# A change to a kernel

A Trainium2 kernel in raw Bass. Each change is traced through the code before it is run; then its result is given, and at the end why.

## The inputs

From the reference program:

~~~python
kernel_name = 'mk_seq_postln_d1_jaxref_r4_d4c86f'
_drawn_inputs = setup_inputs
def setup_inputs(seed: int=0):
    np.random.seed(seed)
    _w = jnp.asarray
    def _L0_attn_setup():
        import jax, jax.numpy as jnp
        import numpy as np
        B, T, D = (2, 512, 1024)
        H = 32
        HKV = 1
        HD = D // H
        key = jax.random.key(seed)
        ks = jax.random.split(key, 9)
        s = lambda fan_in: 1.0 / np.sqrt(fan_in)
        return {'x': jax.random.normal(ks[0], (B, T, D), dtype=jnp.float32), 'wq_w': jax.random.normal(ks[1], (H * HD, D), dtype=jnp.float32) * s(D), 'wq_b': jax.random.normal(ks[2], (H * HD,), dtype=jnp.float32) * 0.02, 'wk_w': jax.random.normal(ks[3], (HKV * HD, D), dtype=jnp.float32) * s(D), 'wk_b': jax.random.normal(ks[4], (HKV * HD,), dtype=jnp.float32) * 0.02, 'wv_w': jax.random.normal(ks[5], (HKV * HD, D), dtype=jnp.float32) * s(D), 'wv_b': jax.random.normal(ks[6], (HKV * HD,), dtype=jnp.float32) * 0.02, 'wo_w': jax.random.normal(ks[7], (D, H * HD), dtype=jnp.float32) * s(H * HD), 'wo_b': jax.random.normal(ks[8], (D,), dtype=jnp.float32) * 0.02}
    _L0_attn_in = _L0_attn_setup()
    def _L0_ffn_setup():
        import jax, jax.numpy as jnp
        import numpy as np
        FP8_MAX = 448.0
        EPS = 1e-12
        key = jax.random.key(seed)
        kx, kw = jax.random.split(key)
        x = jax.random.normal(kx, (8, 512, 1024), dtype=jnp.float32)
        weight = jax.random.normal(kw, (1024, 1024), dtype=jnp.float32) * 0.02
        return {'x': x, 'weight': weight}
    _L0_ffn_in = _L0_ffn_setup()
    _d = {'L0_attn_x': _L0_attn_in['x'], 'L0_attn_wq_w': _L0_attn_in['wq_w'], 'L0_attn_wq_b': _L0_attn_in['wq_b'], 'L0_attn_wk_w': _L0_attn_in['wk_w'], 'L0_attn_wk_b': _L0_attn_in['wk_b'], 'L0_attn_wv_w': _L0_attn_in['wv_w'], 'L0_attn_wv_b': _L0_attn_in['wv_b'], 'L0_attn_wo_w': _L0_attn_in['wo_w'], 'L0_attn_wo_b': _L0_attn_in['wo_b'], 'L0_ffn_weight': _L0_ffn_in['weight']}
    _x0 = _d['L0_attn_x']
    _d['L0_attn_x'] = jax.random.normal(jax.random.fold_in(jax.random.key(seed), 1), (2, 2048, 1024), dtype=_x0.dtype)
    del _x0
    return _d
def setup_inputs(seed=0):
    import zlib
    import numpy as np
    out = dict(_drawn_inputs(seed))
    spreads = {}
    factors = {'L0_attn_wq_b': 31.818, 'L0_attn_wk_b': 64.0, 'L0_attn_wo_b': 3.015}
    for name, (base, spread) in spreads.items():
        noise = np.random.default_rng([zlib.crc32(name.encode()), seed]).standard_normal(out[name].shape)
        drawn = base * np.exp(spread * noise) if base else spread * noise
        out[name] = jnp.asarray(drawn.astype(out[name].dtype))
    for name, factor in factors.items():
        out[name] = (out[name] * factor).astype(out[name].dtype)
    return out
~~~

## The kernel

This version passes the check below. Parts that the changes do not touch are left out, as marked.

~~~python
from contextlib import ExitStack
import concourse.bass as bass
from concourse import mybir
F32 = mybir.dt.float32
F32R = mybir.dt.float32r
BF16 = mybir.dt.bfloat16
I32 = mybir.dt.int32
ALU = mybir.AluOpType
ACT = mybir.ActivationFunctionType
AX = mybir.AxisListType
RMAX = bass.bass_isa.ReduceOp.max
P = 128
# ... lines 13 to 17 left out
def build(nc, x_t, x, w_qkv, b_qkv, w_o, b_o, w_f, out, B, T, H):
    D = x.shape[1]
    HD = D // H
    KT = D // P
    NB = 512
    TB = B * T // NB
    JB = T // NB
    QT = NB // P
    TT = T // P
    TILES = B * TT
    HG = P // HD
    G = H // HG
    MT = G + 1
# ... lines 31 to 39 left out
    NORMS = G // HG
    LN = 6
    LN2 = 6
    assert HG == 4 and NH == 2 and TB == KT and G == 2 * QT and JB % 2 == 0 and TT % 2 == 0 and TILES % 4 == 0
# ... lines 44 to 46 left out
    wf_sim_d = nc.dram_tensor("wf_sim_d", (P, KT, D), F32).ap()
    x1_d = nc.dram_tensor("x1_d", (TILES, P, D), F32).ap()
    x_tiles = x.rearrange("(n p) d -> n p d", p=P)
    x_pairs = x.rearrange("(n i p) d -> n i p d", i=2, p=P)
    xb_d = nc.dram_tensor("xb_d", (TILES, P, D), F32).ap()
    xb_pairs = xb_d.rearrange("(n i) p d -> n i p d", i=2)
    out_tiles = out.rearrange("(n p) d -> n p d", p=P)
    ctx = ExitStack()
    def sem(name):
        return ctx.enter_context(nc.semaphore(name))
    with ctx:
# ... lines 58 to 60 left out
        amax_x = sb("amax_x", [P, TILES])
        amax_w = sb("amax_w", [P, KT])
        small = sb("small", [P, 32])
# ... lines 64 to 71 left out
        with ExitStack() as s:
            w_hi = sb("w_hi", [P, MT, KT, P], F32R, s)
            w_lo = sb("w_lo", [P, G, KT, P], F32R, s)
# ... lines 75 to 79 left out
            xt_raw = sb("xt_raw", [P, KT, NB], F32, s)
            xt_hi = sb("xt_hi", [P, 2, KT, NB], F32R, s)
# ... lines 82 to 86 left out
            bias = sb("bias", [P, MT], F32, s)
# ... lines 88 to 91 left out
            wf_tile = sb("wf_tile", [P, D], F32, s)
# ... lines 93 to 95 left out
            bo = sb("bo", [P, D], F32, s)
            x_row = sb("x_row", [P, 2, D], F32, s)
            zeros = x_row[:, 1, 0:NB]
            k_square = kv_sum[:].bitcast(BF16).rearrange("p (a n) -> p a n", n=NB)
            xt_lo = (xt_lo0, xt_lo1)
            wo_stage = xt_raw[:].rearrange("p (s a) n -> p s (a n)", s=4)
# ... lines 102 to 142 left out
            x1 = sb("x1", [P, 4, D], F32, s)
        bank = ctx.enter_context(nc.psum_tensor("bank", [P, 8, 512], F32))
        Y_BANK, DEN_BANK, KV_BANK = 7, 6, 6
        consts = sem("consts")
        passed = sem("passed")
        w_in = [sem("w_in0"), sem("w_in1")]
# ... lines 149 to 155 stand in the diff
        qkv_done = sem("qkv_done")
        raw_ready = sem("raw_ready")
        kv_upper = sem("kv_upper")
        kv_added = sem("kv_added")
        kv_copies = sem("kv_copies")
        sq_ready = sem("sq_ready")
# ... lines 162 to 175 left out
        bound_steps = sem("bound_steps")
# ... lines 177 to 190 left out
        bo_in = sem("bo_in")
        fixed = sem("fixed")
        x_row_in = [sem("x_row_in0"), sem("x_row_in1")]
        x_row_added = sem("x_row_added")
        xb_sent = [sem("xb_sent0"), sem("xb_sent1")]
# ... lines 196 to 217 left out
        piece_clip = sem("piece_clip")
        piece_sent = sem("piece_sent")
# ... lines 220 to 250 left out
        for n in range(len(groups)):
            at = (begins[n] + lengths[n] + 2) // 2
            den_at.append(max(at, den_at[-1] + 2) if n else at)
        group_of_den = {at: n for n, at in enumerate(den_at[:-1])}
# ... lines 255 to 259 left out
        LAST_A, LAST_B = TILES - 2, TILES - 1
        LAST_GROUP = len(groups) - 1
        WF_ORDER = (6, 7, 4, 5, 0, 1, 2, 3)
        def places(q):
# ... lines 264 to 267 left out
            elif p == len(pairs) - 2:
# ... lines 269 to 273 left out
            return [base + at for at in names]
        def at_place(name):
            return {places(q)[name]: q for q in range(TILES) if places(q)[name] < STEPS}
# ... lines 277 to 280 left out
        for q in range(LAST_A):
            at = places(q)
            for half, first, last in ((0, at[HALF0], at[HALF0_END]), (1, at[HALF1], at[HALF1_END])):
                for place in range(first // 2, last // 2 + 1):
                    fillers.setdefault(place, []).append((q, half, place - first // 2, (last - first) // 2 + 1))
# ... lines 286 to 288 left out
        def key_tile(s):
            n, t = steps[s]
            b, i = tiles[groups[n][0]]
            return b * TT + (i if t == 0 else t - 1)
        def attended(n):
            q, u = groups[n]
# ... lines 295 to 300 stand in the diff
        def one(ap):
            return ap.rearrange("p a n -> p (a n)")
        def flat(ap):
            return ap.rearrange("p k n -> p (k n)")
        block = ctx.enter_context(nc.Block())
        @block.sync
        def _(sp):
            sp.dma_start(bias[:], b_qkv).then_inc(b_in, 16)
            def load_w(m):
                if m >= 2:
# ... lines 311 to 366 stand in the diff
                q, u = groups[n]
                b, i = tiles[q]
                return b * JB + i // QT, slice(u * H // 2, (u + 1) * H // 2), slice(i % QT * P, (i % QT + 1) * P)
            def load_queries(n):
                tb, heads, cols = part_of(n)
                for rows, src in ((0, q_hi_h), (HD, q_lo_h), (2 * HD, q_hi_h)):
                    sp.dma_start(q_st[n % 3][rows:rows + HD].bitcast(F32), src[tb, :, heads, cols]).then_inc(q_in[n % 3], 16)
            def load_maxima(n):
                tb, heads, cols = part_of(n)
                sp.dma_start(q_st[n % 3][SR:SM].bitcast(F32), max_d[:, tb, heads, cols]).then_inc(q_in[n % 3], 16)
            for s in part_sent:
# ... lines 378 to 390 stand in the diff
            sp.sem_inc(project_over, 1)
            needed = sp.value_load(flag[0:1, 0:1], min_val=0, max_val=1)
            with sp.If(needed == 1):
                q_hi_m = q_hi_d.rearrange("t (h p) n -> h p t n", p=HD)
                q_lo_m = q_lo_d.rearrange("t (h p) n -> h p t n", p=HD)
                for s in part_sent:
                    sp.wait_ge(s, 32 * (TB * G // 2 + 1))
                with sp.Fori(0, B) as b:
                    blocks = bass.ds(b * JB, JB)
                    with sp.Fori(0, H // 2) as hp:
                        for r in range(2):
                            n = b * H + r + hp * 2
                            head = bass.ds(hp * 2 + r, 1)
# ... lines 404 to 413 left out
            sp.wait_ge(q_zeroed, 1)
            sp.sem_inc(q_in[0], 16)
            load_queries(1)
            load_maxima(1)
            sp.wait_ge(wo_cut, KT)
# ... lines 419 to 425 stand in the diff
            def store_row(q):
                sp.wait_ge(scaled, q + 1)
                sp.dma_start(x1_d[tile_row(q)], res[:, q % 2]).then_inc(x1_sent[q % 2], 16)
            for s in range(STEPS):
                if s < STEPS:
# ... lines 431 to 435 left out
                if s in row_at:
# ... lines 437 to 440 left out
                    sp.dma_start(res[:, q % 2], xb_d[tile_row(q)]).then_inc(res_in[q % 2], 16)
# ... lines 442 to 455 left out
            sp.wait_ge(x1_sent[1], 16 * (TILES // 2 - 1))
            sp.wait_ge(measured, LAST_B - 1)
            sp.dma_start(res[:, LAST_B % 2], xb_d[tile_row(LAST_B)]).then_inc(res_in[LAST_B % 2], 16)
# ... lines 459 to 468 left out
            for i in range(2):
                sp.wait_ge(x1_sent[i], 16 * (TILES // 2))
            with sp.Fori(1, TILES // 4) as i:
                for r in range(4):
                    sp.wait_ge(f_read, i * 4 + r + 1)
                    sp.dma_start(x1[:, r], x1_d[bass.ds(i * 4 + r, 1)].rearrange("a p d -> p (a d)")).then_inc(x1_in[r], 16)
            for i in range(2):
                sp.wait_ge(y_sent[i], 16 * (TILES // 2 + 1))
        @block.gpsimd
        def _(pool):
            pool.sem_inc(xt_cut, 2)
# ... lines 480 to 506 left out
            def inverse_deviation(moments, done, before):
                wait_apart(pool, done, before + (NH + 1))
                nc.gpsimd.tensor_scalar(moments[:, 1:2], moments[:, 1:2], LN_EPS, None, ALU.add).then_inc(done, 1)
                wait_apart(pool, done, before + (NH + 2))
                nc.gpsimd.tensor_tensor(moments[:, 2:3], moments[:, 1:2], exponent[:], ALU.pow).then_inc(done, 1)
# ... lines 512 to 551 stand in the diff
                nc.gpsimd.tensor_copy(keys[0:SR, blocks], kv[0:SR, blocks]).then_inc(k_hi_cut, 1)
            nc.gpsimd.memset(keys[SR:SM].bitcast(F32), -1.0).then_inc(fixed, 1)
            nc.gpsimd.memset(q_st[0][SR:SM].bitcast(F32), 0.0).then_inc(q_zeroed, 1)
            pool.wait_ge(q_zeroed, 1)
            pool.wait_ge(fixed, FIXED)
# ... lines 557 to 573 left out
            def clip(i, r):
# ... lines 575 to 577 left out
                nc.gpsimd.tensor_scalar(x_sim[:, r % 2], x1[:, r % 4], small[:, 14:15], FP8_MAX, ALU.mult, ALU.min).then_inc(sim_ready, 1)
                wait_apart(pool, sim_ready, n * 2 + 1)
                nc.gpsimd.tensor_scalar(x_sim[:, r % 2], x_sim[:, r % 2], -FP8_MAX, None, ALU.max).then_inc(sim_ready, 1)
            with pool.Fori(0, TILES // 4 - 1) as i:
# ... lines 582 to 584 left out
            i = TILES // 4 - 1
# ... lines 586 to 590 left out
        def _(act):
            act.sem_inc(raw_ready, 2)
            act.sem_inc(sq_ready, 2)
            act.sem_inc(p_done, 2)
            act.sem_inc(pv_moved, 2)
            for s in part_sent:
# ... lines 597 to 610 stand in the diff
                rows = slice(m * P, (m + 1) * P)
                act.dma_start(q_hi_d[bass.ds(tb, 1), rows].rearrange("a p n -> p (a n)"), part_hi[:, m % 2].bitcast(F32)).then_inc(part_sent[m % 2], 16)
                act.dma_start(q_lo_d[bass.ds(tb, 1), rows].rearrange("a p n -> p (a n)"), part_lo[:, m % 2].bitcast(F32)).then_inc(part_sent[m % 2], 16)
            def add_bias(tb, m, at):
                act.wait_ge(qkv_done, tb * MT + (at + 1 + 2 * MT))
                if m == G:
                    nc.scalar.activation(kv_sum[:], bank[2 * HD:P, KV_BANK], ACT.Copy).then_inc(kv_upper, 1)
                    act.wait_ge(kv_added, tb + 1)
                    for c in range(3):
                        nc.scalar.activation(one(kv[c * HD:(c + 1) * HD, bass.ds(tb, 1)]), kv_sum[0:HD], ACT.Identity, bias=bias[0:HD, G:MT]).then_inc(kv_copies, 1)
                    nc.scalar.activation(one(kv[SR:P, bass.ds(tb, 1)]), kv_sum[HD:2 * HD], ACT.Identity, bias=bias[HD:2 * HD, G:MT]).then_inc(kv_copies, 1)
                    act.wait_ge(kv_copies, tb * 4 + 4)
                    act.sem_inc(raw_ready, 1)
                else:
                    u = tb * G + m
                    act.wait_ge(lo_cut, u + 1)
# ... lines 627 to 637 stand in the diff
                    act.wait_ge(k_norm_done, tb - 1)
                nc.scalar.activation(k_square[0:HD, tb % 2], kv[0:HD, tb], ACT.Square).then_inc(k_sq, 1)
            def upper_wo(k):
                act.wait_ge(wo_in[k % 4], 16 * (k // 4 + 1))
                nc.scalar.activation(wo_hi[:, k], wo_stage[:, k % 4], ACT.Copy).then_inc(wo_hi_cut, 1)
            act.wait_ge(fixed, FIXED - 1)
            add_bias(TB - 1, G, 0)
            for m in range(G):
# ... lines 646 to 652 left out
            send(TB - 1, G - 1)
            upper_wo(G - 1)
            act.wait_ge(flag_ready, 1)
            needed = act.value_load(flag[0:1, 0:1], min_val=0, max_val=1)
            with act.If(needed == 1):
                act.sem_inc(m_sent, 32 * JB)
                with act.Fori(0, B) as b:
                    with act.Fori(0, H) as h:
                        act.wait_ge(m_lo_cut, b * H + h + 2)
                        for c, part in ((0, max_hi), (1, max_lo)):
                            for j in range(JB):
                                act.dma_start(max_d[c].rearrange("t h (q p) -> (t h) q p", p=P)[bass.ds(b * (JB * H) + j * H + h, 1)].rearrange("a q p -> (a q) p"),
                                              part[j * QT:(j + 1) * QT].bitcast(F32)).then_inc(m_sent, 16)
            def move(n):
# ... lines 667 to 670 left out
                nc.scalar.activation(attended(n), bank[:, 4 + n % 2], ACT.Copy).then_inc(pv_moved, 1)
            def upper_attended(q):
                act.wait_ge(att_ready, last_group[q] + 3)
                act.wait_ge(y_done, max(2 * q - 2, 0))
                nc.scalar.activation(att_hi[q % 2][:], att[:, q % TILES_KEPT], ACT.Copy).then_inc(att_hi_cut, 1)
# ... lines 676 to 678 left out
            for s in range(STEPS):
# ... lines 680 to 685 left out
                for n in moved_at.get(s, []):
                    if n == 0:
                        for sent in part_sent:
                            act.wait_ge(sent, 32 * (TB * G // 2 + 1))
# ... lines 690 to 694 left out
            def upper_wf(k):
                act.wait_ge(wf_in[k], 16)
                nc.scalar.activation(wf_hi[:, k], wf[:, k], ACT.Copy).then_inc(wf_hi_cut, 1)
# ... lines 698 to 707 left out
            def upper(r, n):
                act.wait_ge(t_done, n + 3)
                act.wait_ge(f_done, n + 1)
                nc.scalar.activation(xs_hi[:, r % 2].rearrange("p k n -> p (k n)"),
                                     bank[:, 2 * (r % 2):2 * (r % 2) + 2].rearrange("p k n -> p (k n)"), ACT.Copy).then_inc(t_hi, 1)
            def store(r, n):
                act.wait_ge(ln2, n * LN2 + 6)
                act.dma_start(out_tiles[bass.ds(n, 1)].rearrange("a p d -> p (a d)"), y2[:, r % 2]).then_inc(y_sent[r % 2], 16)
            upper(0, 0)
            with act.Fori(0, TILES // 4 - 1) as i:
# ... lines 718 to 720 left out
            i = TILES // 4 - 1
# ... lines 722 to 726 left out
        def _(dve):
# ... lines 728 to 732 left out
            def normalise(z, moments, done, before):
                dve.wait_ge(done, before + (NH + 3))
                nc.vector.tensor_scalar(z, z, moments[:, 0:1], moments[:, 2:3], ALU.subtract, ALU.mult).then_inc(done, 1)
            dve.sem_inc(wf_tile_read, 1)
            dve.sem_inc(norm_read, 2)
            dve.sem_inc(lo_cut, 2)
            dve.sem_inc(acc_done, SLOTS)
            dve.sem_inc(att_ready, 2)
            dve.sem_inc(t_lo, 2)
            dve.sem_inc(f_read, 4)
            dve.wait_ge(consts, 6)
            nc.vector.tensor_reduce(r_lower[:], ident[:].rearrange("p (a s i) -> p a s i", s=2, i=REPS // 2)[:, :, 1], AX.XY, ALU.add).then_inc(lower_rows, 1)
# ... lines 745 to 758 stand in the diff
                if m < G:
# ... lines 760 to 765 stand in the diff
            def measure_tile(k):
# ... lines 767 to 777 stand in the diff
                nc.vector.tensor_copy(part_hi[:, m % 2], raw[:, m % 2]).then_inc(hi_cut, 1)
                dve.wait_ge(hi_cut, u + 1)
# ... lines 780 to 799 stand in the diff
                dve.wait_ge(bound_steps, 3)
                nc.vector.reciprocal(small[:, 17:18], small[:, 13:14]).then_inc(bound_steps, 1)
# ... lines 802 to 819 stand in the diff
                nc.vector.reduce_sum(centre[0:SR, b:b + 1], centre_part[0:SR, b * JB:(b + 1) * JB], AX.X).then_inc(k_summed, 1)
                dve.wait_ge(k_summed, TB + 2 * b + 1)
                nc.vector.tensor_scalar(centre[0:SR, b:b + 1], centre[0:SR, b:b + 1], 1.0 / T, None, ALU.mult).then_inc(k_summed, 1)
                dve.wait_ge(k_summed, TB + 2 * b + 2)
                nc.vector.tensor_scalar(keys, keys, centre[0:SR, b:b + 1], None, ALU.subtract).then_inc(centred, 1)
            def lower_keys(pair):
                blocks = slice(2 * pair, 2 * pair + 2)
                dve.wait_ge(k_hi_cut, pair + 1)
                nc.vector.tensor_tensor(keys[2 * HD:SR, blocks], kv[2 * HD:SR, blocks], keys[2 * HD:SR, blocks].bitcast(F32), ALU.subtract).then_inc(k_lo_cut, 1)
            def key_norm(tb):
                dve.wait_ge(k_norm_done, tb + 1)
                nc.vector.reduce_max(norms[0:HD, tb, NORMS:NORMS + 1], bank[0:HD, 6 + tb % 2], AX.X).then_inc(k_norm_read, 1)
            def lower_wo(k):
                dve.wait_ge(wo_hi_cut, k + 1)
                nc.vector.tensor_tensor(wo_lo[:, k], wo_stage[:, k % 4], wo_hi[:, k].bitcast(F32), ALU.subtract).then_inc(wo_cut, 1)
# ... lines 835 to 841 stand in the diff
                    centre_keys(m)
                if m == 2:
                    dve.wait_ge(v_turned, 1)
                    nc.vector.tensor_copy(v_t[:].rearrange("p t q d -> p (t q d)"), bank[:, 4:6].rearrange("p a n -> p (a n)")).then_inc(v_copied, 1)
                if 3 <= m < 7:
# ... lines 847 to 850 left out
            nc.vector.tensor_reduce(small[0:HD, 1:2], one(norms[0:HD, :, NORMS:NORMS + 1]), AX.X, ALU.max).then_inc(bound_steps, 1)
            norm(TB - 1, 1)
            dve.wait_ge(norm_read, TB * NORMS + 2)
            nc.vector.tensor_reduce(small[:, 0:1], norms[:, :, 0:NORMS], AX.XY, ALU.max).then_inc(bound_steps, 1)
            dve.wait_ge(maxima_turned, 1)
            nc.vector.tensor_reduce(small[0:1, 3:5], bank[0:1, 5, 0:2 * P].rearrange("p (a n) -> p a n", n=P), AX.X, ALU.max).then_inc(bound_steps, 1)
            dve.wait_ge(bound_steps, 8)
            nc.vector.tensor_tensor(small[0:1, 6:7], small[0:1, 3:4], small[0:1, 4:5], ALU.mult).then_inc(bound_steps, 1)
            dve.wait_ge(bound_steps, 9)
            nc.vector.tensor_scalar(flag[0:1], small[0:1, 6:7], SAFE_NORMS, None, ALU.is_gt).then_inc(flag_ready, 1)
            lower_wo(G - 2)
# ... lines 862 to 866 left out
            with dve.If(needed == 1):
                dve.sem_inc(m_s_read, 2)
                dve.sem_inc(m_lo_cut, 1)
                dve.wait_ge(project_over, 1)
                with dve.Fori(0, B) as b:
                    with dve.Fori(0, H) as h:
                        n = b * H + h
                        for q in range(TT):
                            scores = bank[:, 4 * (q % 2):4 * (q % 2) + 4].rearrange("p a n -> p (a n)")[:, 0:(q + 1) * P]
                            dve.wait_ge(m_s_done, n * TT + (q + 1))
                            nc.vector.reduce_max(row_max[:, q:q + 1], scores, AX.X).then_inc(m_s_read, 1)
# ... lines 878 to 881 left out
                        nc.vector.tensor_tensor(max_lo[:], bank[0:TT, 0, 0:P], max_hi[:].bitcast(F32), ALU.subtract).then_inc(m_lo_cut, 1)
            def invert(n):
# ... lines 884 to 888 left out
                nc.vector.scalar_tensor_tensor(out=r_parts[:], in0=r_hi[:].bitcast(F32), scalar=r_lower[:], in1=r_den[:], op0=ALU.mult, op1=ALU.add).then_inc(den_read, 1)
# ... lines 890 to 893 left out
            def add_residual(q, half):
                cols = slice(half * 512, (half + 1) * 512)
                dve.wait_ge(y_done, 2 * q + half + 1)
                dve.wait_ge(res_in[q % 2], 16 * (q // 2 + 1))
                nc.vector.tensor_tensor(res[:, q % 2, cols], bank[:, y_bank(q, half)], res[:, q % 2, cols], ALU.add).then_inc(y_read, 1)
            def largest(q):
                dve.wait_ge(scaled, q + 1)
                nc.vector.tensor_reduce(amax_x[:, q:q + 1], res[:, q % 2], AX.X, ALU.max, apply_absolute_value=True).then_inc(measured, 1)
            def lower_attended(q):
                dve.wait_ge(att_hi_cut, q + 1)
                nc.vector.tensor_tensor(att_lo[q % 2][:], att[:, q % TILES_KEPT], att_hi[q % 2][:].bitcast(F32), ALU.subtract).then_inc(att_cut, 1)
            for s in range(STEPS):
                if s < STEPS:
# ... lines 907 to 913 left out
                    elif t == 1:
                        dve.wait_ge(masked, 2 * n + 2)
                        dve.wait_ge(p_done, 2 * s + 4)
                        nc.vector.tensor_tensor(acc[:, n % 2], prob[:, (s - 1) % SLOTS], new, ALU.add).then_inc(acc_done, 2)
                    elif t > 1:
                        dve.wait_ge(p_done, 2 * s + 4)
                        dve.wait_ge(acc_done, s + SLOTS)
                        nc.vector.tensor_tensor(acc[:, n % 2], acc[:, n % 2], new, ALU.add).then_inc(acc_done, 1)
# ... lines 922 to 937 left out
            def lower_wf(i):
                k = WF_ORDER[i]
                dve.wait_ge(wf_hi_cut, i + 1)
                nc.vector.tensor_tensor(wf_lo[:, k], wf[:, k], wf_hi[:, k].bitcast(F32), ALU.subtract).then_inc(wf_cut, 1)
# ... lines 942 to 963 left out
            dve.wait_ge(measured, TILES)
            nc.vector.tensor_reduce(small[:, 8:9], amax_x[:], AX.X, ALU.max).then_inc(scale_steps, 1)
            dve.wait_ge(g_turned, 1)
            nc.vector.reduce_max(small[0:1, 9:10], bank[0:1, 2, 0:P], AX.X).then_inc(scale_steps, 1)
            dve.wait_ge(g_all, 1)
            nc.vector.tensor_scalar(small[:, 12:13], bank[:, 3, 0:1], SCALE_EPS, None, ALU.max).then_inc(scale_steps, 1)
            dve.wait_ge(scale_steps, 3)
            nc.vector.reciprocal(small[:, 16:17], small[:, 12:13]).then_inc(scale_steps, 1)
            dve.wait_ge(scale_steps, 4)
            nc.vector.tensor_scalar(small[:, 14:15], small[:, 16:17], FP8_MAX, None, ALU.mult).then_inc(scale_steps, 1)
            dve.wait_ge(scale_steps, 5)
            dve.wait_ge(x1_in[0], 16)
            nc.vector.tensor_scalar(x_sim[:, 0], x1[:, 0], small[:, 14:15], FP8_MAX, ALU.mult, ALU.min).then_inc(sim_ready, 1)
            dve.wait_ge(sim_ready, 1)
            nc.vector.tensor_scalar(x_sim[:, 0], x_sim[:, 0], -FP8_MAX, None, ALU.max).then_inc(sim_ready, 1)
            nc.vector.tensor_tensor(small[:, 18:19], small[:, 14:15], small[:, 15:16], ALU.mult).then_inc(scale_steps, 1)
            dve.wait_ge(scale_steps, 6)
            nc.vector.reciprocal(small[:, 19:20], small[:, 18:19]).then_inc(scale_steps, 1)
            dve.wait_ge(x1_in[1], 16)
            nc.vector.tensor_scalar(x_sim[:, 1], x1[:, 1], small[:, 14:15], FP8_MAX, ALU.mult, ALU.min).then_inc(sim_ready, 1)
            dve.wait_ge(sim_ready, 3)
            nc.vector.tensor_scalar(x_sim[:, 1], x_sim[:, 1], -FP8_MAX, None, ALU.max).then_inc(sim_ready, 1)
            def lower(r, n):
                dve.wait_ge(t_hi, n + 1)
                dve.wait_ge(f_done, n + 1)
                nc.vector.tensor_tensor(xs_lo[:, r % 2].rearrange("p k n -> p (k n)"),
                                        bank[:, 2 * (r % 2):2 * (r % 2) + 2].rearrange("p k n -> p (k n)"),
                                        xs_hi[:, r % 2].rearrange("p k n -> p (k n)").bitcast(F32), ALU.subtract).then_inc(t_lo, 1)
            def finish(i, r, n):
# ... lines 993 to 996 left out
                nc.vector.scalar_tensor_tensor(out=z, in0=bank[:, 4 + 2 * s:4 + 2 * s + NH].rearrange("p a n -> p (a n)"), scalar=small[:, 19:20],
                                               in1=x1[:, r], op0=ALU.mult, op1=ALU.add).then_inc(f_read, 1)
# ... lines 999 to 1002 left out
            with dve.Fori(0, TILES // 4 - 1) as i:
# ... lines 1004 to 1006 left out
            i = TILES // 4 - 1
# ... lines 1008 to 1012 left out
        def _(pe):
            THREE = ((0, 0), (1, 0), (0, 1))
            pe.sem_inc(qkv_done, 2 * MT)
            pe.sem_inc(norm_done, 2)
            pe.sem_inc(s_done, 1)
            pe.sem_inc(pv_done, SLOTS)
            pe.sem_inc(den_done, 2)
            pe.sem_inc(t_done, 2)
            pe.sem_inc(f_done, 2)
            pe.wait_ge(consts, 8 + HG)
            def norm(tb, i):
                pe.wait_ge(sq_ready, tb * G + (HG * i + HG + 2))
                pe.wait_ge(norm_read, tb * NORMS + (i + 1))
                for j in range(HG):
                    last = nc.tensor.matmul(bank[j * HD:(j + 1) * HD, 2 + i], head_sum[:], sq[:, j], start=True, stop=True, skip_group_check=True)
                last.then_inc(norm_done, 1)
            def project_keys(tb, r):
                pe.wait_ge(w_cut, MT)
                pe.wait_ge(raw_ready, tb * MT + 2)
                pe.wait_ge(xt_cut, tb * 2 + 4)
                for k in range(KT):
                    nc.tensor.matmul(bank[:, KV_BANK], w_hi[:, G, k], xt_hi[:, r, k], start=(k == 0), stop=False, skip_group_check=True)
# ... lines 1035 to 1059 stand in the diff
            def turn_values():
                pe.wait_ge(raw_ready, (TB - 1) * MT + 3)
                for tt in range(TILES):
                    tb, q = tt // QT, tt % QT
                    last = nc.tensor.transpose(bank[:, 4 + tt // (TILES // 2), tt % (TILES // 2) * HD:(tt % (TILES // 2) + 1) * HD],
                                               kv[SR:P, tb, q * P:(q + 1) * P], ident[SR:P, SR:P])
# ... lines 1066 to 1072 left out
            for m in range(G):
                project(TB - 1, 1, m)
                if m == HG:
                    norm(TB - 1, 0)
# ... lines 1077 to 1081 left out
            norm(TB - 1, 1)
            pe.wait_ge(v_copied, 1)
            pe.wait_ge(bound_steps, 7)
            for c in range(2):
                last = nc.tensor.transpose(bank[0:1, 5, c * P:(c + 1) * P], small[:, c:c + 1], ident[:])
# ... lines 1087 to 1089 left out
            with pe.If(needed == 1):
                pe.sem_inc(m_turned, 2)
                with pe.Fori(0, B) as b:
                    with pe.Fori(0, H // 2) as hp:
                        for r in range(2):
                            n = b * H + r + hp * 2
                            pe.wait_ge(m_q_in[r], b * (48 * H // 2) + hp * 48 + 48)
                            for q in range(TT):
# ... lines 1098 to 1101 left out
                                for c in range(q // 4 + 1):
# ... lines 1103 to 1105 left out
                                    nc.tensor.matmul(dst[:, 0:width], queries, one(keys[0:SR, bass.ds(b * JB + c, 1), 0:width]), start=True, stop=not own)
# ... lines 1107 to 1114 left out
            def half_projection(q, half, part, parts):
                todo = [(k, a, c) for k in range(KT) for a, c in THREE]
                cols = slice(half * 512, (half + 1) * 512)
# ... lines 1118 to 1123 left out
                for at in range(len(todo) * part // parts, len(todo) * (part + 1) // parts):
                    k, a, c = todo[at]
                    last = nc.tensor.matmul(dst, (att_hi, att_lo)[a][q % 2][:, k], (wo_hi, wo_lo)[c][:, k, cols],
                                            start=(at == 0), stop=(at == len(todo) - 1), skip_group_check=True)
# ... lines 1128 to 1164 left out
            def between(u):
# ... lines 1166 to 1169 left out
                for q, half, part, parts in fillers.get(u, []):
# ... lines 1171 to 1193 left out
            def product(r, n):
                pe.wait_ge(t_lo, n + 3)
                pe.wait_ge(f_read, n + 3)
                for h in range(NH):
                    cols = slice(h * 512, (h + 1) * 512)
# ... lines 1199 to 1203 left out
            pe.wait_ge(y_read, 2 * TILES)
            pe.wait_ge(scale_steps, 1)
            nc.tensor.transpose(bank[0:1, 2, 0:P], small[:, 8:9], ident[:]).then_inc(g_turned, 1)
            pe.wait_ge(ones_set, 1)
            pe.wait_ge(scale_steps, 2)
            nc.tensor.matmul(bank[:, 3, 0:1], r_hi[0:1].bitcast(F32), small[0:1, 9:10], start=True, stop=True).then_inc(g_all, 1)
            pe.wait_ge(wf_cut, KT)
            turn(0, 0)
            with pe.Fori(0, TILES // 4 - 1) as i:
# ... lines 1213 to 1215 left out
            i = TILES // 4 - 1
# ... lines 1217 to 1222 left out
def kernel(L0_attn_x, L0_attn_wq_w, L0_attn_wq_b, L0_attn_wk_w, L0_attn_wk_b, L0_attn_wv_w, L0_attn_wv_b,
# ... lines 1224 to 1228 left out
    B, T, D = x.shape
# ... lines 1230 to 1232 left out
    flat = x.reshape(B * T, D)
    blocks = flat.reshape(-1, 512, kt, P).transpose(0, 3, 2, 1)
    w_qkv = np.concatenate([np.asarray(w) for w in (L0_attn_wq_w, L0_attn_wk_w, L0_attn_wv_w, L0_attn_wk_w, L0_attn_wv_w)]).T
    b_qkv = np.concatenate([np.asarray(w) for w in (L0_attn_wq_b, L0_attn_wk_b, L0_attn_wv_b, L0_attn_wk_b, L0_attn_wv_b)])
    arrays = {
        "x_t": np.ascontiguousarray(blocks),
        "x": flat,
# ... lines 1240 to 1243 left out
        "w_f": by_partition(np.asarray(L0_ffn_weight)),
# ... lines 1245 to 1251 left out
~~~

## The check

Each version is built for the chip and then run in the instruction-level simulator with its race detector on. The run must end, and the outputs must be finite and agree with the reference within bounds. A version can fail by a data race, a semaphore race, a deadlock, NaN or inf, wrong values, a read of memory that it has not written, or a refusal by the build. The simulator fills memory that was never written with NaN and refuses most reads of bytes that still belong to an earlier tile. The race detector takes semaphore waits and drains, with what follows from them, as order. Queue order serves between TensorE's matmuls and transposes, except in the row-tile case below; on another engine it does not order a compute instruction's write after an earlier compute instruction's read, whatever the distance. It also counts as data races, when nothing orders them, two engines on one PSUM bank and 32-partition quadrant, reads included; two matmuls from different row tiles of one tiling mode into one bank and quadrant; and two Pool instructions in which different Q7 cores both read or both write the same 16 partitions, the cores being counted from each operand's start partition. A wait on an engine's compute instruction covers its earlier compute instructions. Most reads of SBUF or PSUM bytes last written under another tensor's name are refused, padding included.

## Change 1, to the kernel above

~~~diff
--- before.py
+++ after.py
@@ -149,7 +149,9 @@
         w_hi_cut, w_cut = sem("w_hi_cut"), sem("w_cut")
         b_in = sem("b_in")
         zeros_sent = sem("zeros_sent")
-        xt_in = sem("xt_in")
+        xt0_in = [sem(f"xt0_in{i}") for i in range(4)]
+        xt0_hi, xt0_cut = sem("xt0_hi"), sem("xt0_cut")
+        xt_in = [sem("xt_in0"), sem("xt_in1")]
         xt_hi_cut, xt_cut = sem("xt_hi_cut"), sem("xt_cut")
         wf_tile_in = sem("wf_tile_in")
         wf_tile_read = sem("wf_tile_read")
@@ -295,6 +297,19 @@
             return flat(att[:, q % TILES_KEPT, u * HG:(u + 1) * HG])
         def y_bank(q, half):
             return {(LAST_A, 1): 0, (LAST_B, 0): 1, (LAST_B, 1): 2}.get((q, half), Y_BANK)
+        def half_at(b, m):
+            if b == 0:
+                return {5: 0, 7: 1}.get(m)
+            return {1: 0, 4: 1}.get(m) if b < TB - 1 else None
+        def row_at_unit(b, m):
+            if b == TB - 1:
+                return {0: TILES - 2, 1: TILES - 1}.get(m)
+            return (b - 1) * 5 + (2, 3, 5, 6, 7).index(m) if b >= 1 and m in (2, 3, 5, 6, 7) else None
+        def tile_use(b, m):
+            if b >= TB // 2:
+                return KT + (b - TB // 2) * 2 + (2, 6).index(m) if m in (2, 6) else None
+            use = (b - 1) * 3 + m // 3
+            return use if b >= 1 and m % 3 == 0 and use < KT else None
         def wait_apart(eng, semaphore, value):
             eng.wait_ge(semaphore, value)
             eng.sem_inc(passed, 1)
@@ -311,56 +326,51 @@
                     sp.wait_ge(w_cut, m - 1)
                 sp.dma_start(w_stage[:, m % 2], w_qkv[:, m]).then_inc(w_in[m % 2], 16)
             load_w(0)
-            for half in range(2):
+            for quarter in range(4):
+                k = slice(quarter * KT // 4, (quarter + 1) * KT // 4)
+                sp.dma_start(xt_raw[:, k], x_t[0, :, k]).then_inc(xt0_in[quarter], 16)
+            def load_x(tb, half):
                 k = slice(half * KT // 2, (half + 1) * KT // 2)
-                sp.dma_start(xt_raw[:, k], x_t[0, :, k]).then_inc(xt_in, 16)
-                sp.wait_ge(xt_in, 16 * (half + 1))
+                sp.wait_ge(xt_cut, tb * 2 + (half + 1))
+                sp.dma_start(xt_raw[:, k], x_t[tb, :, k]).then_inc(xt_in[half], 16)
             for m in range(1, MT):
                 load_w(m)
+                if m == 6:
+                    load_x(1, 0)
+                    load_x(1, 1)
             sp.dma_start(wf_tile[:], w_f[:, 0]).then_inc(wf_tile_in, 16)
             sp.dma_start(bo[:], b_o).then_inc(bo_in, 16)
             sp.wait_ge(zeros_sent, 32 * H * TB // P)
-            def add_bias_rows(pair):
-                for i in range(2):
-                    sp.wait_ge(xb_sent[i], pair * 16 + 16)
-                    sp.dma_start(x_row[:, i], x_pairs[bass.ds(pair, 1), i].rearrange("a p d -> p (a d)")).then_inc(x_row_in[i], 16)
-                for i in range(2):
-                    sp.wait_ge(x_row_added, pair * 2 + (i + 1))
-                    sp.dma_start(xb_pairs[bass.ds(pair, 1), i].rearrange("a p d -> p (a d)"), x_row[:, i]).then_inc(xb_sent[i], 16)
-            def load_tile(k):
-                sp.wait_ge(wf_tile_read, k + 1)
-                sp.dma_start(wf_tile[:], one(w_f[:, bass.ds(k, 1)])).then_inc(wf_tile_in, 16)
-            def store_piece(k):
-                sp.wait_ge(wf_tile_read, k + (KT + 2))
-                sp.dma_start(one(wf_sim_d[:, bass.ds(k, 1)]), wf_tile[:]).then_inc(piece_sent, 16)
-            def load_piece(k):
-                wait_apart(sp, piece_sent, k * 16)
-                sp.dma_start(wf_tile[:], one(w_f[:, bass.ds(k, 1)])).then_inc(wf_tile_in, 16)
-            def load_x(tb, half):
-                k = slice(half * KT // 2, (half + 1) * KT // 2)
-                sp.wait_ge(xt_cut, tb * 2 + (half + 1))
-                sp.dma_start(xt_raw[:, k], x_t[bass.ds(tb, 1), :, k].rearrange("a p k n -> p (a k) n")).then_inc(xt_in, 16)
-                wait_apart(sp, xt_in, tb * 32 + 16 * (half + 1))
-                add_bias_rows(tb * 2 + (half - 2))
-            with sp.Fori(1, KT // 2) as tb:
-                for half in range(2):
-                    load_x(tb, half)
-                    load_tile(tb * 2 + (half - 1))
-            load_x(KT // 2, 0)
-            load_tile(KT - 1)
-            load_x(KT // 2, 1)
-            sp.wait_ge(wf_tile_read, KT + 1)
-            sp.dma_start(wf_tile[:], w_f[:, 0]).then_inc(wf_tile_in, 16)
-            with sp.Fori(KT // 2 + 1, TB) as tb:
-                for half in range(2):
-                    load_x(tb, half)
-                    store_piece(tb * 2 + (half - 2 - KT))
-                    load_piece(tb * 2 + (half - 1 - KT))
-            for pair in range(TILES // 2 - 2, TILES // 2):
-                add_bias_rows(pair)
+            def load_row(r):
+                sp.dma_start(x_row[:, r % 2], x_tiles[r]).then_inc(x_row_in[r % 2], 16)
+            def next_row(r):
+                sp.wait_ge(x_row_added, r + 1)
+                sp.dma_start(xb_d[r], x_row[:, r % 2]).then_inc(xb_sent[r % 2], 16)
+                if r + 2 < TILES:
+                    sp.wait_ge(xb_sent[r % 2], 16 * (r // 2 + 1))
+                    load_row(r + 2)
+            def next_tile(use):
+                sp.wait_ge(wf_tile_read, use + 2)
+                if use >= KT:
+                    sp.dma_start(wf_sim_d[:, use - KT], wf_tile[:]).then_inc(piece_sent, 16)
+                    sp.wait_ge(piece_sent, 16 * (use - KT + 1))
+                if use + 1 < 2 * KT:
+                    sp.dma_start(wf_tile[:], w_f[:, (use + 1) % KT]).then_inc(wf_tile_in, 16)
+            load_row(0)
+            load_row(1)
+            for b in range(TB - 1):
+                for m in range(G):
+                    if half_at(b, m) is not None and b + 2 < TB:
+                        load_x(b + 2, half_at(b, m))
+                    if row_at_unit(b, m) is not None:
+                        next_row(row_at_unit(b, m))
+                    if tile_use(b, m) is not None:
+                        next_tile(tile_use(b, m))
             sp.wait_ge(xt_cut, 2 * TB + 2)
             for k in range(4):
                 sp.dma_start(wo_stage[:, k], w_o[:, k]).then_inc(wo_in[k], 16)
+            next_row(TILES - 2)
+            next_row(TILES - 1)
             q_hi_h = q_hi_d.rearrange("t (h p) n -> t p h n", p=HD)
             q_lo_h = q_lo_d.rearrange("t (h p) n -> t p h n", p=HD)
             def part_of(n):
@@ -378,13 +388,11 @@
                 sp.wait_ge(s, 32 * (JB * G // 2 + 1))
             sp.wait_ge(qkv_done, (TB + 1) * MT)
             load_queries(0)
-            store_piece(KT - 2)
-            load_piece(KT - 1)
+            next_tile(2 * KT - 2)
             for k in range(4, KT):
-                if k == KT - 1:
-                    store_piece(KT - 1)
                 sp.wait_ge(wo_cut, k - 3)
                 sp.dma_start(wo_stage[:, k % 4], w_o[:, k]).then_inc(wo_in[k % 4], 16)
+            next_tile(2 * KT - 1)
             sp.wait_ge(zeros_sent, 32 * H * TB // P)
             sp.wait_ge(flag_ready, 1)
             sp.wait_ge(qkv_done, (TB + 2) * MT)
@@ -419,7 +427,7 @@
             load_queries(2)
             load_maxima(2)
             for i in range(2):
-                sp.wait_ge(xb_sent[i], 16 * (TILES // 2 + 1))
+                sp.wait_ge(xb_sent[i], 16 * (TILES // 2))
             sp.wait_ge(piece_sent, 16 * KT)
             def load_wf(k):
                 sp.dma_start(wf[:, k], wf_sim_d[:, k]).then_inc(wf_in[k], 16)
@@ -512,40 +520,8 @@
             def shift_of(moments, done, before):
                 wait_apart(pool, done, before + (NH + 3))
                 nc.gpsimd.tensor_scalar(moments[:, 3:4], moments[:, 0:1], moments[:, 2:3], -1.0, ALU.mult, ALU.mult).then_inc(done, 1)
-            def add_bias_row(pair, i):
-                wait_apart(pool, x_row_in[i], pair * 16 + 16)
-                nc.gpsimd.tensor_tensor(x_row[:, i], x_row[:, i], bo[:], ALU.add).then_inc(x_row_added, 1)
-            def cut_x(i, r):
-                tb = i * 2 + r
-                wait_apart(pool, qkv_done, tb * MT + MT)
-                if r == 1:
-                    pool.wait_ge(w_cut, MT)
-                for half in range(2):
-                    k = slice(half * KT // 2, (half + 1) * KT // 2)
-                    u = tb * 2 + half
-                    wait_apart(pool, xt_in, u * 16 + 16)
-                    nc.gpsimd.tensor_copy(xt_hi[:, r, k], xt_raw[:, k]).then_inc(xt_hi_cut, 1)
-                    pool.wait_ge(xt_hi_cut, u + 1)
-                    nc.gpsimd.tensor_tensor(xt_lo[r][:, k], xt_raw[:, k], xt_hi[:, r, k].bitcast(F32), ALU.subtract).then_inc(xt_cut, 1)
-                    for j in range(2):
-                        add_bias_row(tb * 2 + (half - 2), j)
-            for i in range(2):
-                pool.sem_inc(xb_sent[i], 16)
-            pool.wait_ge(bo_in, 16)
-            cut_x(0, 1)
-            with pool.Fori(1, TB // 4) as i:
-                for r in range(2):
-                    cut_x(i, r)
-            cut_x(TB // 4, 0)
             pool.wait_ge(bound_steps, 2)
             nc.gpsimd.partition_all_reduce(small[:, 5:6], small[:, 2:3], P, RMAX).then_inc(bound_all, 1)
-            cut_x(TB // 4, 1)
-            with pool.Fori(TB // 4 + 1, TB // 2) as i:
-                for r in range(2):
-                    cut_x(i, r)
-            for pair in range(TILES // 2 - 2, TILES // 2):
-                for i in range(2):
-                    add_bias_row(pair, i)
             for pair in range(TB // 2):
                 blocks = slice(2 * pair, 2 * pair + 2)
                 pool.wait_ge(k_sq, 2 * pair + 2)
@@ -597,14 +573,14 @@
                 act.sem_inc(s, 32)
             for s in y_sent:
                 act.sem_inc(s, 16)
+            for quarter in range(4):
+                k = slice(quarter * KT // 4, (quarter + 1) * KT // 4)
+                act.wait_ge(xt0_in[quarter], 16)
+                nc.scalar.activation(flat(xt_hi[:, 0, k]), flat(xt_raw[:, k]), ACT.Copy).then_inc(xt0_hi, 1)
             act.wait_ge(consts, 5)
             for c in range(2):
                 for i in range(TB * H // P):
                     act.dma_start(max_d[c].rearrange("t h n -> (t h) n")[i * P:(i + 1) * P], zeros).then_inc(zeros_sent, 16)
-            for half in range(2):
-                k = slice(half * KT // 2, (half + 1) * KT // 2)
-                act.wait_ge(xt_in, 16 * (half + 1))
-                nc.scalar.activation(flat(xt_hi[:, 0, k]), flat(xt_raw[:, k]), ACT.Copy).then_inc(xt_hi_cut, 1)
             act.wait_ge(b_in, 16)
             def send(tb, m):
                 act.wait_ge(lo_cut, tb * G + (m + 3))
@@ -627,11 +603,17 @@
                     nc.scalar.activation(raw[:, m % 2], bank[:, m % 2], ACT.Identity, bias=bias[:, m:m + 1]).then_inc(raw_ready, 1)
                     act.wait_ge(norm_done, tb * NORMS + (m // HG + 2))
                     nc.scalar.activation(sq[:, m % HG], bank[:, m % 2], ACT.Square, bias=bias[:, m:m + 1]).then_inc(sq_ready, 1)
-            with act.Fori(0, TB - 1) as tb:
+            def upper_x(tb, half):
+                k = slice(half * KT // 2, (half + 1) * KT // 2)
+                act.wait_ge(xt_in[half], 16 * tb)
+                nc.scalar.activation(flat(xt_hi[:, tb % 2, k]), flat(xt_raw[:, k]), ACT.Copy).then_inc(xt_hi_cut, 1)
+            for tb in range(TB - 1):
                 for m in range(MT):
                     add_bias(tb, m, m)
                     if m >= 1:
                         send(tb, m - 1)
+                    if half_at(tb, m + 1) is not None:
+                        upper_x(tb + 1, half_at(tb, m + 1))
             def square_keys(tb):
                 act.wait_ge(centred, tb // JB + 1)
                 if tb >= 2:
@@ -745,14 +727,7 @@
             dve.wait_ge(lower_rows, 1)
             nc.vector.tensor_scalar(r_lower[:], r_lower[:], -1.0, None, ALU.mult).then_inc(lower_rows, 1)
             nc.vector.memset(small[:, 0:3], 0.0).then_inc(bound_steps, 1)
-            def lower_x(half):
-                k = slice(half * KT // 2, (half + 1) * KT // 2)
-                dve.wait_ge(xt_hi_cut, half + 1)
-                nc.vector.tensor_tensor(xt_lo[0][:, k], xt_raw[:, k], xt_hi[:, 0, k].bitcast(F32), ALU.subtract).then_inc(xt_cut, 1)
-            for m in range(MT):
-                if m == 1:
-                    lower_x(0)
-                    lower_x(1)
+            def cut_weight(m):
                 dve.wait_ge(w_in[m % 2], 16 * (m // 2 + 1))
                 nc.vector.tensor_copy(w_hi[:, m], w_stage[:, m % 2]).then_inc(w_hi_cut, 1)
                 dve.wait_ge(w_hi_cut, m + 1)
@@ -760,6 +735,24 @@
                     nc.vector.tensor_tensor(w_lo[:, m], w_stage[:, m % 2], w_hi[:, m].bitcast(F32), ALU.subtract).then_inc(w_cut, 1)
                 else:
                     nc.vector.tensor_tensor(w_hi[:, m, :, 2 * HD:P], w_stage[:, m % 2, :, 2 * HD:P], w_hi[:, m, :, 0:2 * HD].bitcast(F32), ALU.subtract).then_inc(w_cut, 1)
+            cut_weight(0)
+            for quarter in range(4):
+                k = slice(quarter * KT // 4, (quarter + 1) * KT // 4)
+                dve.wait_ge(xt0_hi, quarter + 1)
+                nc.vector.tensor_tensor(xt_lo[0][:, k], xt_raw[:, k], xt_hi[:, 0, k].bitcast(F32), ALU.subtract).then_inc(xt0_cut, 1)
+                if quarter % 2 == 1:
+                    dve.wait_ge(xt0_cut, quarter + 1)
+                    dve.sem_inc(xt_cut, 1)
+            for m in range(1, 4):
+                cut_weight(m)
+            def lower_x(tb, half):
+                k = slice(half * KT // 2, (half + 1) * KT // 2)
+                dve.wait_ge(xt_hi_cut, (tb - 1) * 2 + half + 1)
+                nc.vector.tensor_tensor(xt_lo[tb % 2][:, k], xt_raw[:, k], xt_hi[:, tb % 2, k].bitcast(F32), ALU.subtract).then_inc(xt_cut, 1)
+            def add_bias_row(r):
+                dve.wait_ge(bo_in, 16)
+                dve.wait_ge(x_row_in[r % 2], 16 * (r // 2 + 1))
+                nc.vector.tensor_tensor(x_row[:, r % 2], x_row[:, r % 2], bo[:], ALU.add).then_inc(x_row_added, 1)
             def norm(tb, i):
                 dve.wait_ge(norm_done, tb * NORMS + (i + 3))
                 nc.vector.reduce_max(norms[:, bass.ds(tb, 1), i:i + 1].rearrange("p a b -> p (a b)"), bank[:, 2 + i], AX.X).then_inc(norm_read, 1)
@@ -767,11 +760,11 @@
                 dve.wait_ge(wf_tile_in, k * 16 + 16)
                 nc.vector.tensor_reduce(amax_w[:, bass.ds(k, 1)], wf_tile[:], AX.X, ALU.max, apply_absolute_value=True).then_inc(wf_tile_read, 1)
             def clip_tile(k):
-                wait_apart(dve, wf_tile_in, k * 16 + 16)
+                dve.wait_ge(wf_tile_in, k * 16 + 16)
                 nc.vector.tensor_scalar(wf_tile[:], wf_tile[:], small[:, 15:16], FP8_MAX, ALU.mult, ALU.min).then_inc(piece_clip, 1)
-                wait_apart(dve, piece_clip, k + (1 - KT))
+                dve.wait_ge(piece_clip, k + (1 - KT))
                 nc.vector.tensor_scalar(wf_tile[:], wf_tile[:], -FP8_MAX, None, ALU.max).then_inc(wf_tile_read, 1)
-            def cut_queries(tb, m, at, use_tile):
+            def cut_queries(tb, m, at):
                 u = tb * G + m
                 dve.wait_ge(raw_ready, tb * MT + (at + 3))
                 dve.wait_ge(part_sent[m % 2], tb * (16 * G) + 32 * (m // 2 + 1))
@@ -780,20 +773,18 @@
                 nc.vector.tensor_tensor(part_lo[:, m % 2], raw[:, m % 2], part_hi[:, m % 2].bitcast(F32), ALU.subtract).then_inc(lo_cut, 1)
                 if m == HG + 1:
                     norm(tb, 0)
-                if m in (1, 5):
-                    use_tile(tb * 2 + m // 5)
+                if half_at(tb, m) is not None:
+                    lower_x(tb + 1, half_at(tb, m))
+                if row_at_unit(tb, m) is not None:
+                    add_bias_row(row_at_unit(tb, m))
+                if tile_use(tb, m) is not None:
+                    (clip_tile if tile_use(tb, m) >= KT else measure_tile)(tile_use(tb, m))
             def add_lower_keys(tb):
                 dve.wait_ge(kv_upper, tb + 1)
                 nc.vector.tensor_tensor(kv_sum[:], bank[0:2 * HD, KV_BANK], kv_sum[:], ALU.add).then_inc(kv_added, 1)
             def sum_keys(tb, at):
                 dve.wait_ge(raw_ready, tb * MT + (at + 3))
                 nc.vector.reduce_sum(centre_part[0:SR, bass.ds(tb, 1)], one(kv[0:SR, bass.ds(tb, 1)]), AX.X).then_inc(k_summed, 1)
-            def block_work(tb, use_tile):
-                for m in range(G):
-                    cut_queries(tb, m, m, use_tile)
-                norm(tb, 1)
-                add_lower_keys(tb)
-                sum_keys(tb, G)
             def weight_scale():
                 dve.wait_ge(bound_all, 1)
                 nc.vector.tensor_scalar(small[:, 13:14], small[:, 5:6], SCALE_EPS, None, ALU.max).then_inc(bound_steps, 1)
@@ -802,18 +793,20 @@
                 dve.wait_ge(bound_steps, 4)
                 nc.vector.tensor_scalar(small[:, 15:16], small[:, 17:18], FP8_MAX, None, ALU.mult).then_inc(bound_steps, 1)
                 dve.wait_ge(bound_steps, 5)
-            def first_clips(k):
-                if k == KT:
-                    weight_scale()
-                clip_tile(k)
-            with dve.Fori(0, TB // 2) as tb:
-                block_work(tb, measure_tile)
-            dve.wait_ge(wf_tile_read, KT + 1)
-            dve.wait_ge(bound_steps, 1)
-            nc.vector.tensor_reduce(small[:, 2:3], amax_w[:], AX.X, ALU.max).then_inc(bound_steps, 1)
-            block_work(TB // 2, first_clips)
-            with dve.Fori(TB // 2 + 1, TB - 1) as tb:
-                block_work(tb, clip_tile)
+            for tb in range(TB - 1):
+                for m in range(G):
+                    if tb == 0 and m + 4 < MT:
+                        cut_weight(m + 4)
+                    cut_queries(tb, m, m)
+                    if (tb, m) == (3, 4):
+                        dve.wait_ge(wf_tile_read, KT + 1)
+                        dve.wait_ge(bound_steps, 1)
+                        nc.vector.tensor_reduce(small[:, 2:3], amax_w[:], AX.X, ALU.max).then_inc(bound_steps, 1)
+                    if (tb, m) == (4, 0):
+                        weight_scale()
+                norm(tb, 1)
+                add_lower_keys(tb)
+                sum_keys(tb, G)
             def centre_keys(b):
                 keys = kv[0:SR, b * JB:(b + 1) * JB]
                 dve.wait_ge(k_summed, TB + 2 * b)
@@ -835,7 +828,7 @@
             add_lower_keys(TB - 1)
             sum_keys(TB - 1, 0)
             for m in range(G):
-                cut_queries(TB - 1, m, m + 1, clip_tile)
+                cut_queries(TB - 1, m, m + 1)
                 if m >= 2:
                     lower_wo(m - 2)
                 if m < 2:
@@ -1035,25 +1028,29 @@
                 for k in range(KT):
                     last = nc.tensor.matmul(bank[0:2 * HD, KV_BANK], w_hi[:, G, k, 0:2 * HD], xt_lo[r][:, k], start=False, stop=(k == KT - 1), skip_group_check=True)
                 last.then_inc(qkv_done, 1)
-            def project(tb, r, m):
+            def project(tb, r, m, first=False):
                 pe.wait_ge(w_cut, m + 1)
                 pe.wait_ge(sq_ready, tb * G + (m + 1))
                 dst = bank[:, m % 2]
                 for k in range(KT):
-                    if k % (KT // 2) == 0:
+                    if first and k % 2 == 0:
+                        pe.wait_ge(xt0_cut, k // 2 + 1)
+                    elif not first and k % (KT // 2) == 0:
                         pe.wait_ge(xt_cut, tb * 2 + (2 + k // (KT // 2) + 1))
                     for a, c in THREE:
                         last = nc.tensor.matmul(dst, (w_hi, w_lo)[a][:, m, k], (xt_hi[:, r], xt_lo[r])[c][:, k],
                                                 start=(k == 0 and a == c == 0), stop=(k == KT - 1 and c == 1))
                 last.then_inc(qkv_done, 1)
-            def project_block(tb, r):
+            def project_block(tb, r, first=False):
                 for m in range(G):
-                    project(tb, r, m)
+                    project(tb, r, m, first and m == 0)
                     if m == HG:
                         norm(tb, 0)
                 project_keys(tb, r)
                 norm(tb, 1)
-            with pe.Fori(0, TB // 2 - 1) as i:
+            project_block(0, 0, first=True)
+            project_block(1, 1)
+            with pe.Fori(1, TB // 2 - 1) as i:
                 for r in range(2):
                     project_block(i * 2 + r, r)
             project_block(TB - 2, 0)
~~~

### Trace

1. The diff, hunk by hunk.
 - Semaphores: `xt0_in` (four), `xt0_hi`, `xt0_cut`; `xt_in` is split in two.
 - Helpers `half_at`, `row_at_unit` and `tile_use` map unit (b, m) to work.
 - SP: block 0 loads in quarters, block 1 loads after `load_w(6)`; `next_row` and `next_tile` replace the loops; the loops are unrolled; the `wo_stage` loads move before the last two rows.
 - The final `xb_sent` wait falls by 16.
 - Pool: all cutting of x and adding of bias rows goes, with the initial `xb_sent` increments and the `w_cut` wait.
 - ACT: quarter copies of block 0, then `upper_x`.
 - DVE: `cut_weight` is spread out; `lower_x`, `add_bias_row` and unrolled blocks are new; `wait_apart` becomes a plain wait.
 - PE: a `first` path on `xt0_cut`, and blocks 0 and 1 taken out of the loop.

2. Constants: KT=8, TB=8, G=8, MT=9, TILES=32, HG=4, JB=4. Weights: `load_w(m)` waits for `w_cut` m-1. DVE cuts 0, then 1 to 3, then m+4 at (0, m) for m=0..4. `load_w(8)` needs 7, given by cut 6 at (0,2), and cut 8 runs at (0,4). SP's `load_x(1, ·)` stands between loads 6 and 7 and needs `xt_cut` 3 and 4, which the block 0 quarters give before cut 1. No cycle. PE unit m needs m+1, which arrives before DVE's own unit m.

3. Block 0. ACT waits for `xt0_in[quarter]`, copies, and increments `xt0_hi`. DVE waits for quarter+1 and subtracts. At quarters 1 and 3 it waits for `xt0_cut` 2 and 4, then increments `xt_cut`. With Pool's 2 that gives 3 and 4. Could a wait for 3 be met by other increments? DVE's third needs `load_x(1,0)`, which itself waits for 3, so Pool's 2 is always among them. PE's first unit waits for 1..4 at k=0,2,4,6; unit 1 waits for 3 and 4; the keys wait for 4. Each covers both `xt_hi` and `xt_lo`.

4. Later blocks. `lower_x(b+1, h)` brings `xt_cut` to 2(b+1)+2+h+1; `load_x(b+2, h)` waits for 2(b+2)+h+1, the same number. For b=0, h=0 both are 5. For b=5, h=1 `load_x(7,1)` waits for 16, given by `lower_x(6,1)`. The last, `lower_x(7,1)` at (6,4), gives 18 = 2*TB+2, which the `wo_stage` loads await. `upper_x(tb, half)` waits for `xt_in[half]` 16*tb: one load per block from 1, so exact. `xt_hi_cut` reaches (tb-1)*2+half+1 in the same order. The ACT reads of `xt_raw` precede the DVE subtraction by that wait, so reloading is safe.

5. Does `upper_x(tb+1)` overwrite `xt_hi` or `xt_lo` that block tb-1 still reads? ACT issues it after `add_bias(tb, 0)` at the earliest, which waits for `qkv_done` tb*9+19, unit 0 of block tb. The Trainium skill's TensorE page says matmuls complete in program order, so block tb-1 is over. DVE's `lower_x` is at (tb,1) or later, behind `raw_ready`, which carries the same fact.

6. The removed `pool.wait_ge(w_cut, MT)` stood before the odd buffer's first write, so `xt_lo1` may share bytes with `w_stage`; the allocation is left out. The first such write is now `lower_x(1,0)` at (0,5). `cut_weight(8)`, the last reader of `w_stage`, comes at (0,4), and the following `dve.wait_ge(hi_cut, u + 1)` waits on a later DVE instruction and covers it. The placement at 5 and 7 keeps the order even if they alias. `xt_hi` is one tensor whose half 0 is live beside the weights.

7. Rows. `load_row(0)` and `load_row(1)` follow the wait for `zeros_sent` 64, so the `zeros` view is no longer read. `row_at_unit` gives 0..4 for b=1 up to 25..29 for b=6, then 30 and 31 at (7,0) and (7,1). DVE waits for `x_row_in[r%2]` 16*(r//2+1). `next_row(r)` waits for r+1 adds, stores, waits for that store, then loads r+2. Row 30 is loaded in `next_row(28)` and row 31 in `next_row(29)`. `xb_sent` ends at 16*16 each, the new 16*(TILES//2). `bo` is covered by `bo_in`. Each of the two slots has one DMA in flight per semaphore.

8. Weight tiles. Uses 0,1,2 fall in b=1, 3,4,5 in b=2, 6 and 7 at (3,0) and (3,3). At (3,4) `wf_tile_read` 9 = 1+8 holds, and the maximum is taken. Pool sees `bound_steps` 2; its reduction feeds `weight_scale` at (4,0), raising the count to 3, 4, 5 as its waits ask. Use 8 is at (4,2), 13 at (6,6), 14 and 15 at (7,2) and (7,6). `next_tile(7)` reloads tile 0. `clip_tile(8)` waits for `wf_tile_in` 144 and `piece_clip` 1; 15 waits for 256 and 8. The two steps in place are separated by the wait, so the plain waits suffice.

9. Tail for a deadlock. SP after its loop: `wo_stage` 0..3, rows 30 and 31 (adds at (7,0), (7,1)), then `qkv_done` 81 = 18+63, queries, `next_tile(14)`, needing (7,2). The `wo_stage` load for k=7 needs `wo_cut` 4, given at (7,5). DVE at (7,6) needs tile 15 and k=4's stage, both issued by then. `next_tile(15)` follows (7,6). `piece_sent` ends at 128. SP and DVE treat items inside a unit in one order, so neither passes the other.

10. Pool now reaches the key copies with fewer waits behind it. Those copies still wait for `k_sq`, which follows `centred`, after block 7's keys. In the old order Pool did not wait for the last row stores either, so that part is no new exposure. Whether a later tensor lies over `bo` is in left-out lines; nothing printed shows it.

11. PE runs 0, 1, then `Fori(1, 3)` for 2..5, then 6 and 7. Operands keep legal shapes: `flat` on quarter slices, SBUF tensors on DVE and ACT, no new PSUM access. Counter `passed` is awaited nowhere printed.

12. Weighing: no count is off and no cycle appears. The riskiest new access is DVE's `lower_x(1,0)` into `xt_lo[1]` without the old `w_cut` wait, closed by `dve.wait_ge(hi_cut, u + 1)` at unit 4. The remaining doubt is in hidden overlays. The forecast is that the version passes.

Verdict before the run: it passes the check (chance of passing: 82 in 100).

### Result

The version passed the check. It also gave the right result on a Trainium2 chip.

## Why change 1 passed

A near version failed with a semaphore race:

~~~text
SemaphoreRace: SP (I-57) waits for semaphore $108 xt0_in >= 16, which can be met by SP (I-54) (incremented it to 16) and also by SP (I-55) (incremented it to 32): on hardware the wait may pass after either.
~~~

From that version to this one:

~~~diff
--- before.py
+++ after.py
@@ -150,5 +150,6 @@
         b_in = sem("b_in")
         zeros_sent = sem("zeros_sent")
-        xt0_in, xt0_hi, xt0_cut = sem("xt0_in"), sem("xt0_hi"), sem("xt0_cut")
+        xt0_in = [sem(f"xt0_in{i}") for i in range(4)]
+        xt0_hi, xt0_cut = sem("xt0_hi"), sem("xt0_cut")
         xt_in = [sem("xt_in0"), sem("xt_in1")]
         xt_hi_cut, xt_cut = sem("xt_hi_cut"), sem("xt_cut")
@@ -328,7 +329,5 @@
             for quarter in range(4):
                 k = slice(quarter * KT // 4, (quarter + 1) * KT // 4)
-                sp.dma_start(xt_raw[:, k], x_t[0, :, k]).then_inc(xt0_in, 16)
-                if quarter >= 1:
-                    sp.wait_ge(xt0_in, 16 * quarter)
+                sp.dma_start(xt_raw[:, k], x_t[0, :, k]).then_inc(xt0_in[quarter], 16)
             def load_x(tb, half):
                 k = slice(half * KT // 2, (half + 1) * KT // 2)
@@ -577,5 +576,5 @@
             for quarter in range(4):
                 k = slice(quarter * KT // 4, (quarter + 1) * KT // 4)
-                act.wait_ge(xt0_in, 16 * (quarter + 1))
+                act.wait_ge(xt0_in[quarter], 16)
                 nc.scalar.activation(flat(xt_hi[:, 0, k]), flat(xt_raw[:, k]), ACT.Copy).then_inc(xt0_hi, 1)
             act.wait_ge(consts, 5)
~~~

The likeliest break was block 0's first load. Four quarter DMAs go out with no wait between them, each `sp.dma_start(xt_raw[:, k], x_t[0, :, k]).then_inc(xt0_in[quarter], 16)`, and ACT copies each quarter on arrival. It holds because every quarter has its own semaphore: only that quarter's DMA can satisfy `act.wait_ge(xt0_in[quarter], 16)`.

The near version used one `xt0_in`. SP issued quarters 0 and 1, then ran `sp.wait_ge(xt0_in, 16 * quarter)` with quarter = 1. The message names the wait for 16 (I-57) and two SP instructions that can meet it, I-54 and I-55. They bring `xt0_in` to 16 and 32, so they are the DMAs of quarters 0 and 1. The deciding rule comes from the message: a wait must not be one that can also be met by an increment it did not count, unless that increment is ordered after the wait or after the increments that the wait counted; nothing orders quarter 1's DMA after either. The Trainium skill's DMA page gives the chip's side: sharing DMAs in flight can fill the count before the earlier one has fully landed. ACT's wait for 16 could then precede a copy of unlanded bytes (not run).

Later blocks hold by `xt_in[half]`: each reload first waits for the `xt_cut` count given by the preceding block's `lower_x` of that half, or for block 1 by DVE's `sem_inc` after the block 0 quarters.

The trace in hindsight. The forecast was right. Step 3 decided it for block 0, with step 4 for later reloads. Step 3 states the per-quarter wait and takes it as exact, without asking whether DMAs in flight together could share one count, which is what the near version failed on, with two in flight. The recounts agree: `xt_cut` 5, 16 and 18, `wf_tile_in` 144 and 256, `qkv_done` 81, `xb_sent` 256 per slot.

Steps 6 and 10 touch left-out allocation lines: possible aliasing of `xt_lo1` with `w_stage`, and of later tensors with `bo`. The pass settles that the check finds no fault in either; the layout itself stays unseen.

To carry over. When a load is split into several DMAs issued without waits between them, check that each has its own semaphore, or that every increment that a wait on a shared count does not count is ordered after that wait or after the increments it counts.
